# Buffer rebalance in a pairwise bilinear kernel: deeper product ring, single weight staging and output staging buffers, tile sums issued in pairs

A Trainium2 kernel in raw Bass, reviewed for correctness before it was run.

## The reference

~~~python
import numpy as np
import jax
import jax.numpy as jnp
def _softmax(x, axis=-1):
    return jax.nn.softmax(x, axis=axis)
def _gelu(x):
    return jax.nn.gelu(x, approximate=True)
def _silu(x):
    return jax.nn.silu(x)
def _sigmoid(x):
    return jax.nn.sigmoid(x)
def _layernorm(x, axis=-1, eps=1e-05):
    m = jnp.mean(x, axis=axis, keepdims=True)
    v = jnp.var(x, axis=axis, keepdims=True)
    return (x - m) / jnp.sqrt(v + eps)
def _scatter_add(tgt, idx, src, axis=0):
    return tgt.at[idx].add(src)
def _segment_sum(src, seg, n):
    return jax.ops.segment_sum(src, seg, n)
kernel_name = 'mk_rec_standalone_d1_rec_r8_53cfa7'
def setup_inputs(seed: int=0):
    np.random.seed(seed)
    _w = jnp.asarray
    def _rec_inputs():
        import jax
        import jax.numpy as jnp
        _rk = jax.random.key(seed)
        r_x = -0.000392918 + 0.999932 * jax.random.normal(jax.random.fold_in(_rk, 1), (2048, 32, 64), jnp.float32)
        return r_x
    r_x = _rec_inputs()
    def _L0_rec_setup():
        import jax, jax.numpy as jnp
        import numpy as np
        BATCH = 1024
        NUM_FIELDS = 32
        EMBED_DIM = 64
        NUM_IX = NUM_FIELDS * (NUM_FIELDS - 1) // 2
        key = jax.random.key(seed)
        kx, kk = jax.random.split(key)
        x = jax.random.normal(kx, (BATCH, NUM_FIELDS, EMBED_DIM), dtype=jnp.float32)
        fan = EMBED_DIM + EMBED_DIM
        limit = float(np.sqrt(6.0 / fan))
        kernel = jax.random.uniform(kk, (EMBED_DIM, NUM_IX, EMBED_DIM), dtype=jnp.float32, minval=-limit, maxval=limit)
        return {'x': x, 'kernel': kernel}
    _L0_rec_all = _L0_rec_setup()
    _L0_rec_in = {k: v for k, v in _L0_rec_all.items() if k in ('kernel',)}
    del _L0_rec_all
    return {'r_x': r_x, 'L0_rec_kernel': _L0_rec_in['kernel']}
def reference(r_x, L0_rec_kernel):
    import jax
    import jax.numpy as jnp
    def _L0_rec_ref(x, kernel):
        import jax, jax.numpy as jnp
        import numpy as np
        BATCH = 1024
        NUM_FIELDS = 32
        EMBED_DIM = 64
        NUM_IX = NUM_FIELDS * (NUM_FIELDS - 1) // 2
        num_fields = x.shape[1]
        row, col = np.triu_indices(num_fields, k=1)
        p = x[:, row]
        q = x[:, col]
        out = jnp.einsum('bni,oni,bno->bn', p, kernel, q)
        return out
    y = _L0_rec_ref(r_x, L0_rec_kernel)
    return y
_drawn_inputs = setup_inputs
def setup_inputs(seed=0):
    import zlib
    import numpy as np
    out = dict(_drawn_inputs(seed))
    spreads = {}
    factors = {}
    for name, (base, spread) in spreads.items():
        noise = np.random.default_rng([zlib.crc32(name.encode()), seed]).standard_normal(out[name].shape)
        drawn = base * np.exp(spread * noise) if base else spread * noise
        out[name] = jnp.asarray(drawn.astype(out[name].dtype))
    for name, factor in factors.items():
        out[name] = (out[name] * factor).astype(out[name].dtype)
    return out
~~~

## The kernel before

This version passed the check below.

~~~python
from contextlib import ExitStack
import concourse.bass as bass
from concourse import mybir
BATCH = 2048
FIELDS = 32
E = 64
PAIRS = FIELDS * (FIELDS - 1) // 2
NAT = 4
XT = (FIELDS - NAT) // 2
ROUNDS = XT // 2
SINGLE = XT - 1
TILES = 2 * SINGLE + 1
PLACES = SINGLE
CH = 512
CHUNKS = BATCH // CH
HB = BATCH // 2
BT = BATCH // 128
RW = NAT * E
PIECES = 4
PB = BT // PIECES
CORNER = NAT - 1
BLK = 4 * 128
KRING = 3
TBUF, PBUF = 3, 5
GROUP = SINGLE + 1
SUM_LAG = 2
ROW_LAG = 4
def steps(rows_after, tiles):
    out = []
    for t in tiles:
        out.append(("tile", t))
        out += [("row", r) for r, after in rows_after.items() if t in after]
    return out
EVEN_STEPS = steps({0: (0, 1, 3, 4), 1: (6, 7, 9, 10)}, range(0, SINGLE + 1))
ODD_STEPS = steps({2: (15, 16, 18, 19), 3: (21, 22, 23, 24)}, range(SINGLE + 1, TILES))
UNITS = []
for kind, n in EVEN_STEPS + ODD_STEPS:
    if kind == "tile":
        UNITS += [("tile", n, 0), ("tile", n, 1)]
    else:
        UNITS.append(("row", n, sum(u[:2] == ("row", n) for u in UNITS)))
NU = len(UNITS)
ROW_UNITS = [l for l, u in enumerate(UNITS) if u[0] == "row"]
CORNER_UNITS = CORNER * PIECES
T_OF = [l % TBUF for l in range(NU)]
if NU % TBUF == 1:
    T_OF[-1] = 1
P_OF = [l % PBUF for l in range(NU)]
SLOTS = [("row", 0), ("row", 0), 0, 1, 2, 3, 4, 5, ("row", 1), ("row", 1), 6, 7, 8, 9, 10, 11,
         12, SINGLE, SINGLE, 14, ("row", 2), ("row", 2), 15, 16, 17, 18, 19, 20,
         ("row", 3), ("row", 3), 21, 22, 23, 24, 25, 26]
BLOCKS = len(SLOTS) // 4
def slot_of(tile):
    return SLOTS.index(tile)
def last_unit_of_block(b):
    readers = SLOTS[4 * b:4 * b + 4]
    return max(l for l, u in enumerate(UNITS) if (u[:2] if u[0] == "row" else u[1]) in readers)
def last_unit_of_tile(tile):
    return UNITS.index(("tile", tile, 1))
def user_before(l, buffers):
    for back, units in ((0, range(l - 1, -1, -1)), (1, range(NU - 1, l, -1))):
        for m in units:
            if buffers[m] == buffers[l]:
                return back, m
def second_row(place, j):
    most = j if isinstance(j, int) else ROUNDS - 2
    return 0 if place + most < PLACES else (j + (place + 16 - PLACES)) // 16
def build(nc, x, xn, w, wc, out, out_rows):
    f32, f32r = mybir.dt.float32, mybir.dt.float32r
    ALU, ACT, AX = mybir.AluOpType, mybir.ActivationFunctionType, mybir.AxisListType
    ctx = ExitStack()
    with ctx:
        def sb(name, shape, dt=f32):
            return ctx.enter_context(nc.sbuf_tensor(name, shape, dt))
        def sem(name):
            return ctx.enter_context(nc.semaphore(name))
        xs = sb("xs", [128, XT + 2, BATCH])
        xnat = xs[:, XT:XT + 2, :].rearrange("p a b -> p (a b)").rearrange("p (t n) -> p t n", n=RW)
        stack = sb("stack", [128, 4 * BATCH], f32r)
        kraw = sb("kraw", [128, KRING, BLK])
        khi = sb("khi", [128, KRING, BLK], f32r)
        klo = sb("klo", [128, KRING, BLK], f32r)
        prod = sb("prod", [128, PBUF, HB])
        sums = sb("sums", [128, 2, CH])
        row_sums = sb("row_sums", [128, 2, BT, 2, NAT])
        ones = sb("ones", [128, 64])
        tps = ctx.enter_context(nc.psum_tensor("tps", [128, TBUF, HB], f32))
        rps = ctx.enter_context(nc.psum_tensor("rps", [128, 2, CH], f32))
        first_x = list(range(ROUNDS - 1, XT))
        corner_loaded = [sem("corner_a_half_loaded"), sem("corner_a_loaded"), sem("corner_b_loaded")]
        xnat_loaded = sem("xnat_loaded")
        x_loaded = {k: sem(f"x_loaded_{k}") for k in first_x}
        x_rest_loaded = sem("x_rest_loaded")
        kraw_loaded = [sem(f"kraw_loaded_{n}") for n in range(KRING)]
        ones_zeroed = sem("ones_zeroed")
        ones_ready = sem("ones_ready")
        khi_ready = sem("khi_ready")
        klo_ready = sem("klo_ready")
        xtmp_ready = sem("xtmp_ready")
        xhi_ready = sem("xhi_ready")
        xlo_ready = sem("xlo_ready")
        t_ready = sem("t_ready")
        prod_ready = sem("prod_ready")
        tile_summed = sem("tile_summed")
        halves_added = sem("halves_added")
        row_sums_zeroed = sem("row_sums_zeroed")
        row_reduced = sem("row_reduced")
        sums_copied = sem("sums_copied")
        sums_stored = sem("sums_stored")
        rows_stored = [sem("even_rows_stored"), sem("odd_rows_stored")]
        def units_before(i):
            return NU * i + CORNER_UNITS
        def blocks_before(i):
            return BLOCKS * i + CORNER
        def halves_before(i):
            return 8 * i + 2 * CORNER
        def pieces_before(i):
            return 4 * PIECES * i + CORNER_UNITS
        def row_of(engine, i):
            return ROUNDS - 1 - i if isinstance(i, int) else engine.snap(i * -1 + (ROUNDS - 1))
        block = ctx.enter_context(nc.Block())
        @block.sync
        def _(sp):
            def load_corner(n):
                for top in (0, E):
                    sp.dma_start(kraw[top:top + E, n, :RW], wc[n]).then_inc(kraw_loaded[n], 16)
            def load_block(i, b, first):
                n = b % KRING
                sp.wait_ge(klo_ready, blocks_before(i) + b - KRING + 1)
                for top in (0, E):
                    sp.dma_start(kraw[top:top + E, n, :], w[i, b]).then_inc(kraw_loaded[n], 16)
            def load_x(k):
                sp.dma_start(xs[:, k, :], x[k]).then_inc(x_loaded[k], 16)
            load_corner(0)
            sp.dma_start(xs[:, 0, :HB], x[XT, :, :HB]).then_inc(corner_loaded[0], 16)
            sp.dma_start(xs[:, 0, HB:], x[XT, :, HB:]).then_inc(corner_loaded[1], 16)
            load_corner(1)
            sp.dma_start(xs[0:E, 1, :], x[XT + 1, 0:E, :]).then_inc(corner_loaded[2], 16)
            load_corner(2)
            sp.dma_start(xnat, xn).then_inc(xnat_loaded, 16)
            for k in first_x[:2]:
                load_x(k)
            for b in range(BLOCKS):
                load_block(0, b, True)
                if b < KRING:
                    for k in first_x[2 + 2 * b:4 + 2 * b]:
                        load_x(k)
                elif b - KRING < ROUNDS - 1:
                    sp.wait_ge(xlo_ready, halves_before(0))
                    k = ROUNDS - 2 - (b - KRING)
                    sp.dma_start(xs[:, k, :], x[k]).then_inc(x_rest_loaded, 16)
            with sp.Fori(1, ROUNDS) as i:
                for b in range(BLOCKS):
                    load_block(i, b, False)
        @block.scalar
        def _(act):
            def split_half(k, odd, slot, h):
                src = slice(E * odd, E * odd + E)
                dst = slice(E * (1 - odd), E * (1 - odd) + E)
                at = slot * BATCH + h * HB
                source = xs[src, k, h * HB:(h + 1) * HB]
                nc.scalar.activation(stack[src, at:at + HB], source, ACT.Copy).then_inc(xtmp_ready, 1)
                nc.scalar.activation(stack[dst, at:at + HB], source, ACT.Copy).then_inc(xhi_ready, 1)
            def even_half(i, j, n, h, first):
                if h == 0:
                    if first:
                        act.wait_ge(t_ready, PIECES if n == 0 else CORNER_UNITS)
                        act.wait_ge(x_loaded[ROUNDS + i if n else j], 16)
                    else:
                        act.wait_ge(t_ready, units_before(i - 1) + last_unit_of_tile(SINGLE - 1 + n) + 1)
                split_half(ROUNDS + i if n else j, 0, n, h)
            def odd_half(i, j, n, h):
                if h == 0:
                    act.wait_ge(t_ready, units_before(i))
                split_half(ROUNDS + i if n else j, 1, 2 + n, h)
            def weights(i, b, back=0):
                n = b % KRING
                act.wait_ge(kraw_loaded[n], 32 * (KRING * i + b // KRING + 2))
                if back == "corner":
                    act.wait_ge(t_ready, (b + 1) * PIECES)
                else:
                    act.wait_ge(t_ready, units_before(i - back) + last_unit_of_block((b - KRING) % BLOCKS) + 1)
                nc.scalar.activation(khi[:, n, :], kraw[:, n, :], ACT.Copy).then_inc(khi_ready, 1)
            def store_rows(i, odd):
                act.wait_ge(row_reduced, pieces_before(i) + 2 * PIECES * (odd + 1))
                act.dma_start(out_rows[i, odd], row_sums[:, odd]).then_inc(rows_stored[odd], 16)
            def store_sums(i, odd, first):
                act.wait_ge(tile_summed, TILES * i + (TILES if odd else GROUP))
                if not first:
                    act.wait_ge(sums_stored, 16 * (2 * i + odd))
                nc.scalar.activation(sums[:, odd, :], rps[:, odd, :], ACT.Copy).then_inc(sums_copied, 1)
                act.wait_ge(sums_copied, 2 * i + odd + 1)
                act.dma_start(out[2 * i + odd], sums[:, odd, :]).then_inc(sums_stored, 16)
            def corner():
                for n in range(CORNER):
                    act.wait_ge(kraw_loaded[n], 32)
                    nc.scalar.activation(khi[:, n, :RW], kraw[:, n, :RW], ACT.Copy).then_inc(khi_ready, 1)
                    for h in range(2):
                        act.wait_ge(corner_loaded[2 if n == 2 else max(n, h)], 16)
                        split_half(n // 2, n % 2, (0, 2, 1)[n], h)
            def even_part(i, j, first):
                weights(i, 2, "corner" if first else 1)
                odd_half(i, j, 0, 0)
                if not first:
                    store_sums(i - 1, 1, False)
                    store_rows(i - 1, 1)
                weights(i, 3)
                odd_half(i, j, 0, 1)
                weights(i, 4)
                odd_half(i, j, 1, 0)
                odd_half(i, j, 1, 1)
                weights(i, 5)
            def odd_part(i, following, j, last, first=False):
                weights(i, 6)
                if not last:
                    even_half(following, j, 0, 0, False)
                store_sums(i, 0, first)
                store_rows(i, 0)
                if not last:
                    even_half(following, j, 0, 1, False)
                weights(i, 7)
                weights(i, 8)
                if not last:
                    even_half(following, j, 1, 0, False)
                    even_half(following, j, 1, 1, False)
                    weights(following, 0, 1)
                    weights(following, 1, 1)
            corner()
            for h in range(2):
                even_half(0, ROUNDS - 1, 0, h, True)
                weights(0, h, "corner")
            for h in range(2):
                even_half(0, ROUNDS - 1, 1, h, True)
            act.wait_ge(row_reduced, CORNER_UNITS)
            for odd in range(2):
                act.dma_start(out_rows[ROUNDS, odd], row_sums[:, odd]).then_inc(rows_stored[odd], 16)
            even_part(0, ROUNDS - 1, True)
            act.wait_ge(x_rest_loaded, 16 * (ROUNDS - 1))
            odd_part(0, 1, ROUNDS - 2, False, True)
            even_part(1, ROUNDS - 2, False)
            with act.Fori(2, ROUNDS) as i:
                j = row_of(act, i)
                odd_part(i - 1, i, j, False)
                even_part(i, j, False)
            odd_part(ROUNDS - 1, ROUNDS, None, True)
            store_sums(ROUNDS - 1, 1, False)
            store_rows(ROUNDS - 1, 1)
            act.wait_ge(sums_stored, 16 * 2 * ROUNDS)
            for odd in range(2):
                act.wait_ge(rows_stored[odd], 16 * (ROUNDS + 1))
        @block.gpsimd
        def _(pool):
            nc.gpsimd.memset(row_sums[:, :, :, :, :], 0.0).then_inc(row_sums_zeroed, 1)
            nc.gpsimd.memset(ones[:, :], 0.0).then_inc(ones_zeroed, 1)
            pool.wait_ge(ones_zeroed, 1)
            nc.gpsimd.memset(ones[0:E, 32:33], 1.0).then_inc(ones_ready, 1)
            nc.gpsimd.memset(ones[E:2 * E, 33:34], 1.0).then_inc(ones_ready, 1)
            pool.wait_ge(ones_ready, 2)
            pool.wait_ge(row_sums_zeroed, 1)
            def low_half(k, odd, slot, h, nth):
                src = slice(E * odd, E * odd + E)
                at = slot * BATCH + h * HB
                pool.wait_ge(xtmp_ready, nth)
                nc.gpsimd.tensor_tensor(stack[src, at:at + HB], xs[src, k, h * HB:(h + 1) * HB],
                                        stack[src, at:at + HB].bitcast(f32), ALU.subtract).then_inc(xlo_ready, 1)
            def even_half(i, j, n, h):
                low_half(ROUNDS + i if n else j, 0, n, h, halves_before(i) + 2 * n + h + 1)
            def odd_half(i, j, n, h, blocks, pieces):
                pool.wait_ge(klo_ready, blocks)
                if not (isinstance(pieces, int) and pieces == 0):
                    pool.wait_ge(halves_added, 2 * pieces)
                low_half(ROUNDS + i if n else j, 1, 2 + n, h, halves_before(i) + 4 + 2 * n + h + 1)
                pool.wait_ge(xlo_ready, halves_before(i) + 4 + 2 * n + h + 1)
            def weights(i, b, cols=BLK, nth=None):
                n = b % KRING
                pool.wait_ge(khi_ready, blocks_before(i) + b + 1 if nth is None else nth)
                nc.gpsimd.tensor_tensor(klo[:, n, :cols], kraw[:, n, :cols], khi[:, n, :cols].bitcast(f32),
                                        ALU.subtract).then_inc(klo_ready, 1)
            def piece(i, n):
                l = ROW_UNITS[n]
                v = prod[:, P_OF[l], :].rearrange("p (n o) -> p n o", o=E)
                pool.wait_ge(prod_ready, units_before(i) + l + 1)
                for m, width in enumerate((E // 2, E // 4)):
                    if m:
                        pool.wait_ge(halves_added, 2 * (4 * PIECES * i + n) + 1)
                    nc.gpsimd.tensor_tensor(v[:, :, 0:width], v[:, :, 0:width], v[:, :, width:2 * width],
                                            ALU.add).then_inc(halves_added, 1)
            def even_part(i, j):
                blocks, pieces = blocks_before(i), 4 * PIECES * i
                weights(i, 2)
                piece(i, 0)
                piece(i, 1)
                odd_half(i, j, 0, 0, blocks + 3, pieces + 2)
                piece(i, 2)
                piece(i, 3)
                weights(i, 3)
                odd_half(i, j, 0, 1, blocks + 4, pieces + 4)
                piece(i, 4)
                weights(i, 4)
                piece(i, 5)
                odd_half(i, j, 1, 0, blocks + 5, pieces + 6)
                piece(i, 6)
                piece(i, 7)
                odd_half(i, j, 1, 1, blocks + 5, pieces + 8)
                weights(i, 5)
            def odd_part(i, following, j, last):
                weights(i, 6)
                if not last:
                    even_half(following, j, 0, 0)
                piece(i, 8)
                piece(i, 9)
                if not last:
                    even_half(following, j, 0, 1)
                piece(i, 10)
                weights(i, 7)
                piece(i, 11)
                weights(i, 8)
                if not last:
                    even_half(following, j, 1, 0)
                piece(i, 12)
                piece(i, 13)
                if not last:
                    even_half(following, j, 1, 1)
                    weights(following, 0)
                piece(i, 14)
                piece(i, 15)
                if not last:
                    weights(following, 1)
            for n in range(CORNER):
                weights(0, n, RW, n + 1)
            pool.wait_ge(xlo_ready, halves_before(0))
            even_half(0, ROUNDS - 1, 0, 0)
            weights(0, 0)
            even_half(0, ROUNDS - 1, 0, 1)
            weights(0, 1)
            even_half(0, ROUNDS - 1, 1, 0)
            even_half(0, ROUNDS - 1, 1, 1)
            even_part(0, ROUNDS - 1)
            with pool.Fori(1, ROUNDS) as i:
                j = row_of(pool, i)
                odd_part(i - 1, i, j, False)
                even_part(i, j)
            odd_part(ROUNDS - 1, ROUNDS, None, True)
        @block.tensor
        def _(pe):
            def x_parts(odd, place, j, c):
                at = 2 * odd * BATCH + c * CH + second_row(place, j) * BATCH
                return stack[:, at:at + CH] if isinstance(at, int) else stack[:, bass.ds(at, CH)]
            def tile_half(j, tile, h, buf):
                if tile == SINGLE:
                    terms = [(slot_of(tile), lambda c: stack[:, 2 * BATCH + c * CH:2 * BATCH + (c + 1) * CH]),
                             (slot_of(tile) + 1, lambda c: stack[:, BATCH + c * CH:BATCH + (c + 1) * CH])]
                else:
                    odd = int(tile > SINGLE)
                    terms = [(slot_of(tile), lambda c: x_parts(odd, tile - (SINGLE + 1) * odd, j, c))]
                passes = [(part, slot, x_of) for slot, x_of in terms for part in (khi, klo)]
                for m, (part, slot, x_of) in enumerate(passes):
                    at = slot % 4 * 128
                    for c in range(2):
                        last = nc.tensor.matmul(tps[:, buf, c * CH:(c + 1) * CH],
                                                part[:, slot // 4 % KRING, at:at + 128], x_of(2 * h + c),
                                                start=m == 0, stop=m == len(passes) - 1)
                return last
            def row_piece(stack_slot, ring, piece, buf, skip=0):
                for t in range(PB):
                    first = stack_slot * BATCH + (piece * PB + t) * 128
                    for part in (khi, klo):
                        last = nc.tensor.matmul(tps[:, buf, t * RW + skip * E:(t + 1) * RW],
                                                stack[:, first:first + 128], part[:, ring, skip * E:RW],
                                                start=part is khi, stop=part is klo)
                return last
            def unit(i, j, l, first):
                kind, n, h = UNITS[l]
                back, user = user_before(l, T_OF)
                pe.wait_ge(prod_ready, units_before(i) if first and back else units_before(i - back) + user + 1)
                slot = slot_of(n) if kind == "tile" else SLOTS.index(("row", n))
                if h == 0:
                    last_slot = slot + (n == SINGLE and kind == "tile")
                    pe.wait_ge(klo_ready, blocks_before(i) + last_slot // 4 + 1)
                half = h if kind == "tile" else h * 2 // PIECES
                need = None
                if kind == "row":
                    need = n
                elif n in (0, SINGLE, SINGLE + 1):
                    need = {0: 0, SINGLE: 2, SINGLE + 1: 2}[n]
                elif (n - (SINGLE + 1) * (n > SINGLE)) + ROUNDS - 1 >= PLACES:
                    need = 1 + 2 * (n > SINGLE)
                if need is not None:
                    pe.wait_ge(xhi_ready, halves_before(i) + 2 * need + half + 1)
                    pe.wait_ge(xlo_ready, halves_before(i) + 2 * need + half + 1)
                if kind == "tile":
                    last = tile_half(j, n, h, T_OF[l])
                else:
                    last = row_piece(n, slot // 4 % KRING, h, T_OF[l])
                last.then_inc(t_ready, 1)
            def sum_tile(i, tile, first):
                odd = int(tile > SINGLE)
                place = tile - GROUP * odd
                if place == 0 and not first:
                    pe.wait_ge(sums_copied, 2 * i - 1 + odd)
                l = last_unit_of_tile(tile)
                pe.wait_ge(prod_ready, units_before(i) + l + 1)
                for c in range(CHUNKS):
                    last = nc.tensor.matmul(rps[32 * c:32 * c + 32, odd, :],
                                            ones[:, 32 - 2 * place:64 - 2 * place],
                                            prod[:, P_OF[l - 1 + c // 2], c % 2 * CH:(c % 2 + 1) * CH],
                                            start=place == 0, stop=place == GROUP - 1 - odd)
                last.then_inc(tile_summed, 1)
            def round_(i, j, first):
                for l in range(NU):
                    unit(i, j, l, first)
                    due = l - SUM_LAG
                    if due >= 0 and UNITS[due][0] == "tile" and UNITS[due][2]:
                        sum_tile(i, UNITS[due][1], first)
                    if due < 0 and not first and UNITS[due][0] == "tile" and UNITS[due][2]:
                        sum_tile(i - 1, UNITS[due][1], False)
            for n in range(CORNER_UNITS):
                row, piece = n // PIECES, n % PIECES
                if n >= TBUF:
                    pe.wait_ge(prod_ready, n - TBUF + 1)
                pe.wait_ge(klo_ready, row + 1)
                pe.wait_ge(xhi_ready, 2 * row + piece * 2 // PIECES + 1)
                pe.wait_ge(xlo_ready, 2 * row + piece * 2 // PIECES + 1)
                row_piece((0, 2, 1)[row], row, piece, n % TBUF, row + 1).then_inc(t_ready, 1)
            pe.wait_ge(ones_ready, 2)
            round_(0, ROUNDS - 1, True)
            with pe.Fori(1, ROUNDS) as i:
                j = row_of(pe, i)
                round_(i, j, False)
            sum_tile(ROUNDS - 1, TILES - 1, False)
        @block.vector
        def _(dve):
            def reduce_row(buf, half, place, piece, terms, skip=0):
                v = prod[:, buf, :].rearrange("p (t c o) -> p t c o", c=NAT, o=E)[:, :, skip:, 0:terms]
                nc.vector.tensor_reduce(row_sums[:, half, piece * PB:(piece + 1) * PB, place, skip:], v,
                                        AX.X, ALU.add).then_inc(row_reduced, 1)
            def multiply_row(piece, tbuf, pbuf, skip=0):
                def of(a):
                    return a.rearrange("p (t n) -> p t n", n=RW)[:, :, skip * E:]
                nc.vector.tensor_tensor(of(prod[:, pbuf, :]), of(tps[:, tbuf, :]),
                                        xnat[:, piece * PB:(piece + 1) * PB, skip * E:],
                                        ALU.mult).then_inc(prod_ready, 1)
            def multiply_half(i, j, tile, h, tbuf, pbuf):
                b = slice(h * HB, (h + 1) * HB)
                if tile == SINGLE:
                    for rows, k in ((slice(0, E), j), (slice(E, 2 * E), ROUNDS + i)):
                        last = nc.vector.tensor_tensor(prod[rows, pbuf, :], tps[rows, tbuf, :],
                                                       xs[rows, k, b], ALU.mult)
                else:
                    place = tile if tile < SINGLE else tile - SINGLE - 1
                    second = second_row(place, j)
                    k = j + (place + 1) if isinstance(second, int) and not second else \
                        (j * (second * -1 + 1) + (place + 1)) % (XT + 2)
                    last = nc.vector.tensor_tensor(prod[:, pbuf, :], tps[:, tbuf, :], xs[:, k, b], ALU.mult)
                last.then_inc(prod_ready, 1)
            def unit(i, j, l, first):
                kind, n, h = UNITS[l]
                back, user = user_before(l, P_OF)
                if not (first and back):
                    if UNITS[user][0] == "tile":
                        dve.wait_ge(tile_summed, TILES * (i - back) + UNITS[user][1] + 1)
                    else:
                        dve.wait_ge(row_reduced, pieces_before(i - back) + ROW_UNITS.index(user) + 1)
                dve.wait_ge(t_ready, units_before(i) + l + 1)
                if kind == "tile":
                    multiply_half(i, j, n, h, T_OF[l], P_OF[l])
                else:
                    multiply_row(h, T_OF[l], P_OF[l])
            def reduce_due(i, l):
                due = l - ROW_LAG
                if due in ROW_UNITS:
                    _, row, piece = UNITS[due]
                    n = ROW_UNITS.index(due)
                    if n in (0, 2 * PIECES):
                        dve.wait_ge(rows_stored[row // 2], 16 * (i + 1))
                    dve.wait_ge(halves_added, 2 * (4 * PIECES * i + n + 1))
                    reduce_row(P_OF[due], row // 2, row % 2, piece, E // 4)
            def round_(i, j, first):
                for l in range(NU):
                    reduce_due(i, l)
                    if first and UNITS[l][0] == "tile" and UNITS[l][2] == 0 and UNITS[l][1] + 1 < len(first_x):
                        dve.wait_ge(x_loaded[first_x[UNITS[l][1] + 1]], 16)
                    unit(i, j, l, first)
            for n in range(CORNER):
                src = slice(E * (n % 2), E * (n % 2) + E)
                for h in range(2):
                    at = (0, 2, 1)[n] * BATCH + h * HB
                    dve.wait_ge(xtmp_ready, 2 * n + h + 1)
                    nc.vector.tensor_tensor(stack[src, at:at + HB], xs[src, n // 2, h * HB:(h + 1) * HB],
                                            stack[src, at:at + HB].bitcast(f32), ALU.subtract)\
                        .then_inc(xlo_ready, 1)
            dve.wait_ge(xnat_loaded, 16)
            dve.wait_ge(row_sums_zeroed, 1)
            for n in range(CORNER_UNITS + 1):
                if n < CORNER_UNITS:
                    if n >= PBUF:
                        dve.wait_ge(row_reduced, n - PBUF + 1)
                    dve.wait_ge(t_ready, n + 1)
                    multiply_row(n % PIECES, n % TBUF, n % PBUF, n // PIECES + 1)
                if n:
                    row, piece = (n - 1) // PIECES, (n - 1) % PIECES
                    dve.wait_ge(prod_ready, n)
                    reduce_row((n - 1) % PBUF, row // 2, row % 2, piece, E, row + 1)
            dve.wait_ge(row_reduced, CORNER_UNITS)
            dve.wait_ge(x_loaded[first_x[0]], 16)
            round_(0, ROUNDS - 1, True)
            dve.wait_ge(x_rest_loaded, 16 * (ROUNDS - 1))
            with dve.Fori(1, ROUNDS) as i:
                j = row_of(dve, i)
                round_(i, j, False)
def tiles_of_round(i):
    j = ROUNDS - 1 - i
    even = [(2 * j, k) for k in range(j + 1, XT)] + [(2 * (XT - 1 - j), k) for k in range(XT - j, XT)]
    return even, [(r + 1, k) for r, k in even]
def rows_of_round(i):
    j = ROUNDS - 1 - i
    return 2 * j, 2 * (XT - 1 - j), 2 * j + 1, 2 * (XT - 1 - j) + 1
def pair_number(r, c):
    return r * FIELDS - r * (r + 1) // 2 + c - r - 1
def kernel(r_x, L0_rec_kernel):
    import numpy as np
    import concourse.bacc as bacc
    from concourse.bass_utils import run_bass_kernel_spmd
    x = np.asarray(r_x)
    wk = np.asarray(L0_rec_kernel)
    xt = np.ascontiguousarray(x.transpose(1, 2, 0)).reshape(FIELDS // 2, 2 * E, BATCH)
    xn = np.ascontiguousarray(x[:, FIELDS - NAT:].reshape(BT, 128, RW).transpose(1, 0, 2))
    by_in = wk.transpose(2, 1, 0)
    by_out = wk.transpose(0, 1, 2)
    wt = np.zeros((ROUNDS, E, 4 * BLOCKS, 2, E), wk.dtype)
    wc = np.zeros((CORNER, E, NAT, E), wk.dtype)
    order = np.zeros((2 * ROUNDS, 16, 2), np.int64) - 1
    row_order = np.zeros((ROUNDS + 1, 2, 2, NAT), np.int64) - 1
    last_fields = range(FIELDS - NAT, FIELDS)
    for i in range(ROUNDS):
        j = ROUNDS - 1 - i
        for odd, tiles in enumerate(tiles_of_round(i)):
            for s, (r, k) in enumerate(tiles):
                for m in range(2):
                    n = pair_number(r, 2 * k + m)
                    wt[i, :, slot_of(s + (SINGLE + 1) * odd), m] = by_in[:, n]
                    order[2 * i + odd, s, m] = n
        top = pair_number(2 * j, 2 * j + 1)
        low = pair_number(2 * (XT - 1 - j), 2 * (XT - 1 - j) + 1)
        wt[i, :, slot_of(SINGLE), 0] = by_out[:, top]
        wt[i, :, slot_of(SINGLE) + 1, 1] = by_in[:, low]
        order[2 * i, SINGLE] = top, low
        for row, r in enumerate(rows_of_round(i)):
            for m, c in enumerate(last_fields):
                n = pair_number(r, c)
                wt[i, :, SLOTS.index(("row", row)) + m // 2, m % 2] = by_in[:, n]
                row_order[i, row // 2, row % 2, m] = n
    for row in range(CORNER):
        for m in range(row + 1, NAT):
            n = pair_number(FIELDS - NAT + row, FIELDS - NAT + m)
            wc[row, :, m] = by_in[:, n]
            row_order[ROUNDS, row // 2, row % 2, m] = n
    wt = np.ascontiguousarray(wt.reshape(ROUNDS, E, BLOCKS, BLK).transpose(0, 2, 1, 3))
    wc = wc.reshape(CORNER, E, RW)
    f32 = mybir.dt.float32
    nc = bacc.Bacc("TRN2", target_bir_lowering=False, num_devices=1)
    arrays = {"x_t": xt, "x_nat": xn, "w_t": wt, "w_corner": wc}
    args = [nc.dram_tensor(name, a.shape, f32, kind="ExternalInput").ap() for name, a in arrays.items()]
    args += [nc.dram_tensor("sums_t", (2 * ROUNDS, 128, CH), f32, kind="ExternalOutput").ap(),
             nc.dram_tensor("row_sums_t", (ROUNDS + 1, 2, 128, BT, 2, NAT), f32, kind="ExternalOutput").ap()]
    build(nc, *args)
    got = run_bass_kernel_spmd(nc, [arrays], core_ids=[0]).results[0]
    tiles = np.asarray(got["sums_t"]).reshape(2 * ROUNDS, CHUNKS, 32, CH).transpose(1, 3, 0, 2).reshape(BATCH, -1)
    rows = np.asarray(got["row_sums_t"]).transpose(3, 2, 0, 1, 4, 5).reshape(BATCH, -1)
    result = np.empty((BATCH, PAIRS), x.dtype)
    for source, where in ((tiles, order.reshape(-1)), (rows, row_order.reshape(-1))):
        result[:, where[where >= 0]] = source[:, where >= 0]
    return result
~~~

## The change

The product ring `prod` grows from five to seven buffers so that VectorE can run further ahead of the consumers of its products. The space comes from staging raw weights in one `kraw` buffer instead of three and outgoing sums in one `sums` buffer instead of two. TensorE now issues the ones-matmul sums for two tiles together, which groups the changes of stationary operand. The order of weight splits and x splits in the odd part, and the loading of the remaining x rows, are adjusted to the shorter staging pipeline.

~~~diff
--- before.py
+++ after.py
@@ -20,9 +20,9 @@
 PB = BT // PIECES
 CORNER = NAT - 1
 BLK = 4 * 128
 KRING = 3
-TBUF, PBUF = 3, 5
+TBUF, PBUF = 3, 7
 GROUP = SINGLE + 1
 SUM_LAG = 2
 ROW_LAG = 4
 def steps(rows_after, tiles):
@@ -76,23 +76,24 @@
             return ctx.enter_context(nc.semaphore(name))
         xs = sb("xs", [128, XT + 2, BATCH])
         xnat = xs[:, XT:XT + 2, :].rearrange("p a b -> p (a b)").rearrange("p (t n) -> p t n", n=RW)
         stack = sb("stack", [128, 4 * BATCH], f32r)
-        kraw = sb("kraw", [128, KRING, BLK])
+        kraw = sb("kraw", [128, BLK])
         khi = sb("khi", [128, KRING, BLK], f32r)
         klo = sb("klo", [128, KRING, BLK], f32r)
         prod = sb("prod", [128, PBUF, HB])
-        sums = sb("sums", [128, 2, CH])
+        sums = sb("sums", [128, CH])
         row_sums = sb("row_sums", [128, 2, BT, 2, NAT])
         ones = sb("ones", [128, 64])
         tps = ctx.enter_context(nc.psum_tensor("tps", [128, TBUF, HB], f32))
         rps = ctx.enter_context(nc.psum_tensor("rps", [128, 2, CH], f32))
         first_x = list(range(ROUNDS - 1, XT))
+        rest_x = list(range(ROUNDS - 2, -1, -1))
         corner_loaded = [sem("corner_a_half_loaded"), sem("corner_a_loaded"), sem("corner_b_loaded")]
         xnat_loaded = sem("xnat_loaded")
         x_loaded = {k: sem(f"x_loaded_{k}") for k in first_x}
         x_rest_loaded = sem("x_rest_loaded")
-        kraw_loaded = [sem(f"kraw_loaded_{n}") for n in range(KRING)]
+        kraw_loaded = sem("kraw_loaded")
         ones_zeroed = sem("ones_zeroed")
         ones_ready = sem("ones_ready")
         khi_ready = sem("khi_ready")
         klo_ready = sem("klo_ready")
@@ -121,15 +122,16 @@
         block = ctx.enter_context(nc.Block())
         @block.sync
         def _(sp):
             def load_corner(n):
+                if n:
+                    sp.wait_ge(klo_ready, n)
                 for top in (0, E):
-                    sp.dma_start(kraw[top:top + E, n, :RW], wc[n]).then_inc(kraw_loaded[n], 16)
-            def load_block(i, b, first):
-                n = b % KRING
-                sp.wait_ge(klo_ready, blocks_before(i) + b - KRING + 1)
+                    sp.dma_start(kraw[top:top + E, :RW], wc[n]).then_inc(kraw_loaded, 16)
+            def load_block(i, b):
+                sp.wait_ge(klo_ready, blocks_before(i) + b)
                 for top in (0, E):
-                    sp.dma_start(kraw[top:top + E, n, :], w[i, b]).then_inc(kraw_loaded[n], 16)
+                    sp.dma_start(kraw[top:top + E, :], w[i, b]).then_inc(kraw_loaded, 16)
             def load_x(k):
                 sp.dma_start(xs[:, k, :], x[k]).then_inc(x_loaded[k], 16)
             load_corner(0)
             sp.dma_start(xs[:, 0, :HB], x[XT, :, :HB]).then_inc(corner_loaded[0], 16)
@@ -140,19 +142,19 @@
             sp.dma_start(xnat, xn).then_inc(xnat_loaded, 16)
             for k in first_x[:2]:
                 load_x(k)
             for b in range(BLOCKS):
-                load_block(0, b, True)
-                if b < KRING:
+                load_block(0, b)
+                if b < 3:
                     for k in first_x[2 + 2 * b:4 + 2 * b]:
                         load_x(k)
-                elif b - KRING < ROUNDS - 1:
+                elif b < 6:
                     sp.wait_ge(xlo_ready, halves_before(0))
-                    k = ROUNDS - 2 - (b - KRING)
-                    sp.dma_start(xs[:, k, :], x[k]).then_inc(x_rest_loaded, 16)
+                    for k in rest_x[2 * (b - 3):2 * (b - 2)]:
+                        sp.dma_start(xs[:, k, :], x[k]).then_inc(x_rest_loaded, 16)
             with sp.Fori(1, ROUNDS) as i:
                 for b in range(BLOCKS):
-                    load_block(i, b, False)
+                    load_block(i, b)
         @block.scalar
         def _(act):
             def split_half(k, odd, slot, h):
                 src = slice(E * odd, E * odd + E)
@@ -174,28 +176,28 @@
                     act.wait_ge(t_ready, units_before(i))
                 split_half(ROUNDS + i if n else j, 1, 2 + n, h)
             def weights(i, b, back=0):
                 n = b % KRING
-                act.wait_ge(kraw_loaded[n], 32 * (KRING * i + b // KRING + 2))
+                act.wait_ge(kraw_loaded, 32 * (blocks_before(i) + b + 1))
                 if back == "corner":
                     act.wait_ge(t_ready, (b + 1) * PIECES)
                 else:
                     act.wait_ge(t_ready, units_before(i - back) + last_unit_of_block((b - KRING) % BLOCKS) + 1)
-                nc.scalar.activation(khi[:, n, :], kraw[:, n, :], ACT.Copy).then_inc(khi_ready, 1)
+                nc.scalar.activation(khi[:, n, :], kraw[:, :], ACT.Copy).then_inc(khi_ready, 1)
             def store_rows(i, odd):
                 act.wait_ge(row_reduced, pieces_before(i) + 2 * PIECES * (odd + 1))
                 act.dma_start(out_rows[i, odd], row_sums[:, odd]).then_inc(rows_stored[odd], 16)
             def store_sums(i, odd, first):
                 act.wait_ge(tile_summed, TILES * i + (TILES if odd else GROUP))
-                if not first:
+                if not first or odd:
                     act.wait_ge(sums_stored, 16 * (2 * i + odd))
-                nc.scalar.activation(sums[:, odd, :], rps[:, odd, :], ACT.Copy).then_inc(sums_copied, 1)
+                nc.scalar.activation(sums[:, :], rps[:, odd, :], ACT.Copy).then_inc(sums_copied, 1)
                 act.wait_ge(sums_copied, 2 * i + odd + 1)
-                act.dma_start(out[2 * i + odd], sums[:, odd, :]).then_inc(sums_stored, 16)
+                act.dma_start(out[2 * i + odd], sums[:, :]).then_inc(sums_stored, 16)
             def corner():
                 for n in range(CORNER):
-                    act.wait_ge(kraw_loaded[n], 32)
-                    nc.scalar.activation(khi[:, n, :RW], kraw[:, n, :RW], ACT.Copy).then_inc(khi_ready, 1)
+                    act.wait_ge(kraw_loaded, 32 * (n + 1))
+                    nc.scalar.activation(khi[:, n, :RW], kraw[:, :RW], ACT.Copy).then_inc(khi_ready, 1)
                     for h in range(2):
                         act.wait_ge(corner_loaded[2 if n == 2 else max(n, h)], 16)
                         split_half(n // 2, n % 2, (0, 2, 1)[n], h)
             def even_part(i, j, first):
@@ -218,11 +220,12 @@
                 store_rows(i, 0)
                 if not last:
                     even_half(following, j, 0, 1, False)
                 weights(i, 7)
+                if not last:
+                    even_half(following, j, 1, 0, False)
                 weights(i, 8)
                 if not last:
-                    even_half(following, j, 1, 0, False)
                     even_half(following, j, 1, 1, False)
                     weights(following, 0, 1)
                     weights(following, 1, 1)
             corner()
@@ -234,9 +237,9 @@
             act.wait_ge(row_reduced, CORNER_UNITS)
             for odd in range(2):
                 act.dma_start(out_rows[ROUNDS, odd], row_sums[:, odd]).then_inc(rows_stored[odd], 16)
             even_part(0, ROUNDS - 1, True)
-            act.wait_ge(x_rest_loaded, 16 * (ROUNDS - 1))
+            act.wait_ge(x_rest_loaded, 16 * len(rest_x))
             odd_part(0, 1, ROUNDS - 2, False, True)
             even_part(1, ROUNDS - 2, False)
             with act.Fori(2, ROUNDS) as i:
                 j = row_of(act, i)
@@ -273,9 +276,9 @@
                 pool.wait_ge(xlo_ready, halves_before(i) + 4 + 2 * n + h + 1)
             def weights(i, b, cols=BLK, nth=None):
                 n = b % KRING
                 pool.wait_ge(khi_ready, blocks_before(i) + b + 1 if nth is None else nth)
-                nc.gpsimd.tensor_tensor(klo[:, n, :cols], kraw[:, n, :cols], khi[:, n, :cols].bitcast(f32),
+                nc.gpsimd.tensor_tensor(klo[:, n, :cols], kraw[:, :cols], khi[:, n, :cols].bitcast(f32),
                                         ALU.subtract).then_inc(klo_ready, 1)
             def piece(i, n):
                 l = ROW_UNITS[n]
                 v = prod[:, P_OF[l], :].rearrange("p (n o) -> p n o", o=E)
@@ -313,11 +316,11 @@
                     even_half(following, j, 0, 1)
                 piece(i, 10)
                 weights(i, 7)
                 piece(i, 11)
+                if not last:
+                    even_half(following, j, 1, 0)
                 weights(i, 8)
-                if not last:
-                    even_half(following, j, 1, 0)
                 piece(i, 12)
                 piece(i, 13)
                 if not last:
                     even_half(following, j, 1, 1)
@@ -405,16 +408,19 @@
                                             ones[:, 32 - 2 * place:64 - 2 * place],
                                             prod[:, P_OF[l - 1 + c // 2], c % 2 * CH:(c % 2 + 1) * CH],
                                             start=place == 0, stop=place == GROUP - 1 - odd)
                 last.then_inc(tile_summed, 1)
+            def sums_due(i, l, first):
+                for tile in range(TILES):
+                    second = tile if tile == TILES - 1 else tile | 1
+                    if last_unit_of_tile(second) + SUM_LAG == l:
+                        sum_tile(i, tile, first)
             def round_(i, j, first):
                 for l in range(NU):
                     unit(i, j, l, first)
-                    due = l - SUM_LAG
-                    if due >= 0 and UNITS[due][0] == "tile" and UNITS[due][2]:
-                        sum_tile(i, UNITS[due][1], first)
-                    if due < 0 and not first and UNITS[due][0] == "tile" and UNITS[due][2]:
-                        sum_tile(i - 1, UNITS[due][1], False)
+                    if not first:
+                        sums_due(i - 1, l + NU, False)
+                    sums_due(i, l, first)
             for n in range(CORNER_UNITS):
                 row, piece = n // PIECES, n % PIECES
                 if n >= TBUF:
                     pe.wait_ge(prod_ready, n - TBUF + 1)
@@ -503,9 +509,9 @@
                     reduce_row((n - 1) % PBUF, row // 2, row % 2, piece, E, row + 1)
             dve.wait_ge(row_reduced, CORNER_UNITS)
             dve.wait_ge(x_loaded[first_x[0]], 16)
             round_(0, ROUNDS - 1, True)
-            dve.wait_ge(x_rest_loaded, 16 * (ROUNDS - 1))
+            dve.wait_ge(x_rest_loaded, 16 * len(rest_x))
             with dve.Fori(1, ROUNDS) as i:
                 j = row_of(dve, i)
                 round_(i, j, False)
 def tiles_of_round(i):
~~~

## The check

The check is the build for the chip, then a run in the instruction-level simulator with its race detector on. The run must end, and the outputs must be finite and agree with the reference within bounds. The ways it can end:

A. it passes
B. a data race: two accesses to the same memory (SBUF, PSUM or DRAM) that nothing orders, a PSUM bank conflict among them
C. a semaphore race: a wait that different increments can meet, or an increment or clear that is not ordered with a wait and can change what the wait sees
D. deadlock or hang: instructions wait on each other for ever, whether the build finds the cycle, the simulator stops, or the run times out
E. NaN or inf turns up in an output or on the way
F. wrong values: finite, but they differ from the reference by more than the check allows
G. a read of memory that was never written or still holds another tile's data, or an access out of bounds
H. the build refuses the kernel: no space, an operand or instruction that the hardware rules do not allow, or a check of the builder such as low-precision accumulation
I. the chip stops the program with an error

## The review, before the run

**Space.** Per partition: `xs` 128 KiB, `stack` 32, `kraw` 2, `khi` 6, `klo` 6, `prod` 28, `sums` 2, `row_sums` 1, `ones` 0.25. That is 205.25 KiB. The Trainium skill's SBUF page gives about 208 KiB usable, so it fits. PSUM is unchanged at 6 + 2 banks.

**kraw, now single.** SP writes it; ACT (`khi`) and Pool (`klo`) read it.
- `sp.wait_ge(klo_ready, blocks_before(i) + b)` holds each load until the previous block's subtract is done. That subtract waited on `khi_ready`, so both readers are covered.
- Corner loads wait for `klo_ready` 1 and 2. Block 0 waits for 3.
- Each load adds 32. The waits are 32, 64, 96, then `32 * (9i + 3 + b + 1)`, which match.
- Only one load is in flight, so no later DMA can fill an earlier count.

**khi/klo rings.** They stay three deep and are still guarded by `last_unit_of_block((b - KRING) % BLOCKS)`. Nine blocks divide by three.

**prod ring.** 70 units divide by 7, so the ring closes over a round.
- `user_before` gives l-7, or 63+l of the previous round for l<7.
- Round 0 starts after `row_reduced` reaches 12, so the corner's buffers are free.
- In the corner, `n - PBUF + 1` is the correct count.
- Row buffers are reduced at unit +4, before reuse at +7.

**Paired sums.** Pairs (0,1)…(24,25) are summed after units 6, 11, 17, 22, 27, 33, 37, 41, 47, 52, 57, 63, 69.
- Tile 26 falls at 71, which is unit 1 of the next round through `l + NU`. The trailing `sum_tile` covers the last round.
- `tile_summed` still rises in tile order.
- GROUP is 14, so no pair crosses the two `rps` banks, and start/stop places are intact.
- VectorE needs tile t's buffer at first(t)+7. The PE needs products through last(t|1) at most to reach the sum. The widest pair spans four units, for example 11 to 15: the sum comes after unit 17 and the buffer is needed at unit 18. No cycle.

**Least trusted place: deadlock through the single kraw.** ACT's `weights(b+1)` now waits on Pool's `weights(b)`, so everything ahead of that in Pool's queue matters.
- Block 4 needs klo 3, behind pieces 0–3 (product unit 13), and t_ready 16.
- Block 7 needs klo 6, ahead of piece 8, and t_ready 38. PE first needs klo 7 at unit 54; Pool reaches it after piece 10 (unit 48).
- Pool's `even_half(following, j, 1, 0)` now precedes `weights(i, 8)`. ACT makes the same move, so its `xtmp_ready` arrives without khi 8.
- Block 8 needs t_ready 52 and klo 7. PE needs klo 8 at unit 60; Pool reaches it after piece 11 (unit 51).
- The next round's block 0 needs klo 8. Block 1 needs the new klo 0, ahead of pieces 14 and 15, and t_ready 66.
- VectorE's reductions at units 55, 60, 66 and 69 need pieces 11, 12, 14 and 15. Each is reachable by then.

**Stack reuse.** The moved split writes slot 1 after t_ready 36, past tile 13, its last reader. Later odd tiles read slots 2 and 3.

**x_rest.** Six loads go out at b = 3, 4, 5, two each, and both waits use 16·6. Rows 1 and 0 go out at b = 5, after klo 8. ACT's `xhi` reads of the corner rows reach that point through PE's `xhi_ready` wait, t_ready 12, khi and klo. Rows 6–13 are still all issued by b = 2, and no x wait feeds back on a blocked load.

**sums.** `if not first or odd` waits for `16 * (2i + odd)`, exactly the number of earlier stores. Only the very first copy skips the wait. `rps` reuse is still gated by `sums_copied`.

**Uninitialised data and numerics.** Corner loads and reads both cover `:RW`; blocks cover all 512 columns. `prod` buffers 5 and 6 are written before they are read. The arithmetic and accumulation order are unchanged.

Chances: A 88%, B 3%, C 2%, D 3%, E 0.5%, F 1%, G 0.5%, H 1.5%, I 0.5%.

Forecast: A

## The result

The version passed the check.

## An earlier try

An earlier version of this change deadlocked:

~~~text
DeadlockException: Deadlock detected!
simulate(): machine quiescent with 23 timeline(s) still parked — deadlock:
  core 0 I-102: parked on SemWait { wait: SyncWait { sync_type: semaphore, id: 117, ant_name: Some("klo_ready"), wait_mode: sem_ge_imm, wait_value: Some(10), wait_reg: None }, receive_overhead_ns: 0 }
  core 0 I-1634: parked on DeviceAcquire { device: Engine { engine: PE, component: WAIT_STAGE }, role: OTHER, parts: DeviceParts { mask: 65535, mode: 0 } }
  core 0 I-1634: parked on SemWait { wait: SyncWait { sync_type: semaphore, id: 117, ant_name: Some("klo_ready"), wait_mode: sem_ge_imm, wait_value: Some(10), wait_reg: None }, receive_overhead_ns: 29 }
  core 0 I-1635: parked on DeviceAcquire { device: Engine { engine: PE, component: WAIT_STAGE }, role: OTHER, parts: DeviceParts { mask: 65535, mode: 0 } }
  core 0 I-1636: parked on DeviceAcquire { device: Engine { engine: PE, component: WAIT_STAGE }, role: OTHER, parts: DeviceParts { mask: 65535, mode: 0 } }
  core 0 I-1637: parked on DeviceAcquire { device: Engine { engine: PE, component: WAIT_STAGE }, role: OTHER, parts: DeviceParts { mask: 65535, mode: 0 } }
[cut]
~~~

From that version to this one:

~~~diff
--- before.py
+++ after.py
@@ -87,6 +87,7 @@
         tps = ctx.enter_context(nc.psum_tensor("tps", [128, TBUF, HB], f32))
         rps = ctx.enter_context(nc.psum_tensor("rps", [128, 2, CH], f32))
         first_x = list(range(ROUNDS - 1, XT))
+        rest_x = list(range(ROUNDS - 2, -1, -1))
         corner_loaded = [sem("corner_a_half_loaded"), sem("corner_a_loaded"), sem("corner_b_loaded")]
         xnat_loaded = sem("xnat_loaded")
         x_loaded = {k: sem(f"x_loaded_{k}") for k in first_x}
@@ -143,13 +144,13 @@
                 load_x(k)
             for b in range(BLOCKS):
                 load_block(0, b)
-                if b < KRING:
+                if b < 3:
                     for k in first_x[2 + 2 * b:4 + 2 * b]:
                         load_x(k)
-                elif b - KRING < ROUNDS - 1:
+                elif b < 6:
                     sp.wait_ge(xlo_ready, halves_before(0))
-                    k = ROUNDS - 2 - (b - KRING)
-                    sp.dma_start(xs[:, k, :], x[k]).then_inc(x_rest_loaded, 16)
+                    for k in rest_x[2 * (b - 3):2 * (b - 2)]:
+                        sp.dma_start(xs[:, k, :], x[k]).then_inc(x_rest_loaded, 16)
             with sp.Fori(1, ROUNDS) as i:
                 for b in range(BLOCKS):
                     load_block(i, b)
@@ -237,7 +238,7 @@
             for odd in range(2):
                 act.dma_start(out_rows[ROUNDS, odd], row_sums[:, odd]).then_inc(rows_stored[odd], 16)
             even_part(0, ROUNDS - 1, True)
-            act.wait_ge(x_rest_loaded, 16 * (ROUNDS - 1))
+            act.wait_ge(x_rest_loaded, 16 * len(rest_x))
             odd_part(0, 1, ROUNDS - 2, False, True)
             even_part(1, ROUNDS - 2, False)
             with act.Fori(2, ROUNDS) as i:
@@ -509,7 +510,7 @@
             dve.wait_ge(row_reduced, CORNER_UNITS)
             dve.wait_ge(x_loaded[first_x[0]], 16)
             round_(0, ROUNDS - 1, True)
-            dve.wait_ge(x_rest_loaded, 16 * (ROUNDS - 1))
+            dve.wait_ge(x_rest_loaded, 16 * len(rest_x))
             with dve.Fori(1, ROUNDS) as i:
                 j = row_of(dve, i)
                 round_(i, j, False)
~~~

## Which parts matter

Each of these was run through the same check:

- the change without its part at lines 125 to 178 (from `for top in (0, E):`) of the kernel before: was refused by the build ("IndexError: too many indices for AP: access pattern is 2-dimensional, but 3 were indexed /   line 571, in kernel: build(nc, *args) /   line 123, in build: @block.sync")

## Why

**Where the change could have hung.** With one `kraw`, SP's wait became `sp.wait_ge(klo_ready, blocks_before(i) + b)`. Before, it was `+ b - KRING + 1`. With CORNER = 3, round 0's load of block 7 now waits for `klo_ready` 10 and block 8's for 11. They used to wait for 8 and 9.

The earlier try kept one remaining x row behind each of blocks 3 to 8. In code order it ran as follows.
- SP issues the loads and rows at b = 3, 4, 5 and 6, so `x_rest_loaded` can reach 64. Then it waits at block 7 for `klo_ready` 10.
- ACT ends `even_part(0, ...)` with `weights(i, 5)`. It then waits for 16·6 = 96 on `x_rest_loaded`. Only afterwards does `odd_part` run `weights(i, 6)`.
- Pool's `weights(i, 6)` gives the tenth `klo_ready`, and it first waits for `khi_ready` 10 from that ACT instruction.

SP therefore waits for Pool, Pool for ACT, and ACT for rows that SP has not reached. The tool text agrees: I-102 and I-1634 are both parked on `klo_ready` with value 10. PE's first use of block 6 also waits for 3 + 6 + 1 = 10. I-102's engine is not printed, but the value fits SP's block 7 load.

**Why this version does not hang there.** `rest_x[2 * (b - 3):2 * (b - 2)]` issues all six rows at b = 3, 4 and 5. The last needs only `klo_ready` 8, which is block 4's subtract, inside `even_part`. ACT's wait comes after `even_part`, so nothing SP needs for those rows lies behind it. The two versions differ only in this schedule and in writing the count as `len(rest_x)`, and one hung while the other passed.

**Overwriting rows 1 and 0.** They held corner fields. `sp.wait_ge(xlo_ready, halves_before(0))` covers VectorE's reads. ACT's reads are covered through PE's `xhi_ready` waits, `t_ready` 12, and the khi and klo of block 2.

**kraw contents.** A `klo` subtract follows its `khi` copy, so `klo_ready` covers both readers. Each load adds 32, and ACT's wait counts `blocks_before(i) + b + 1` loads. A wait one lower on SP would let the load overwrite `kraw` under Pool's read (not run).

**prod and paired sums.** There are 70 units, and 70 is a multiple of 7. Tiles 4 and 5, one of several equally wide pairs, span units 11 to 15. The pair is summed after PE unit 17, which needs the product of unit 14, and VectorE needs buffer 4 again at unit 18. By count, SUM_LAG = 6 would put that sum after unit 21. Unit 21 needs product 18, which waits for the sum: a hang (not run).

**sums.** `act.wait_ge(sums_stored, 16 * (2 * i + odd))` equals all earlier stores. Without it, a copy could overwrite tile sums still being stored (not run).

**What is not settled.** The run with a part left out was refused because three indices met a two-dimensional `kraw`. It shows only that the edits belong together. Nothing shown tests the moved `even_half(following, j, 1, 0)` apart from the rest of the change. By reading, neither order makes a cycle. Nothing shown measures speed.

## On a chip

No run on a chip is shown, so timing and port contention remain open. The Trainium skill's page "DMA: Bandwidth & Descriptors" warns that DMAs sharing a semaphore can satisfy a partial count early. By the code, `kraw_loaded` has only one block's two DMAs in flight and `x_rest_loaded` is awaited at its full 96, so neither wait relies on a partial count.

## The review in hindsight

The forecast was right. It chose the right place to distrust, "deadlock through the single kraw", and worked out product counts and the position in Pool's queue of several blocks. Those numbers hold.

One real gap remains. For the remaining rows the review checked that "Six loads go out at b = 3, 4, 5, two each, and both waits use 16·6". It noted that the last follows klo 8, and then went on to the data hazard. It never placed ACT's `act.wait_ge(x_rest_loaded, 16 * len(rest_x))` against `weights(0, 6)`. Given that placement, SP's schedule of the rows separates this version from the one that deadlocked. The sentence "no x wait feeds back on a blocked load" stands beside rows 6–13 and is asserted without the order behind it. One more line would have closed it: the last row needs `klo_ready` 8, ACT's wait precedes block 6's khi, and so any row behind block 7 or later would close a cycle.

## What to carry to other kernels

When a staging ring gets shallower, list everything the loading engine issues after each load, because all of it inherits the tighter wait. For each unrelated transfer in that queue, find its consumer's wait and check that no step needed to release the load lies behind that wait in code order. Matching totals are not enough: the earlier try waited for the right total of x rows and still deadlocked, because the last rows sat behind a load that could not be released.
